# A change to a kernel

A Trainium2 kernel in raw Bass. Each change is traced through the code before it is run; then its result is given, and at the end why.

## The inputs

The reference program's inputs, by name, type and shape:

~~~text
x: float32 [8, 256, 256]
cond_2048: float32 [8, 512]
mask_BxSx1_fk1: float32 [8, 256, 1]
L0_cond_ln_g: float32 [256]
L0_cond_ln_b: float32 [256]
L0_cond_ada_w: float32 [768, 512]
L0_cond_ada_b: float32 [768]
L0_cond_in_proj_w: float32 [1024, 256]
L0_cond_conv_w: float32 [512, 4]
L0_cond_conv_b: float32 [512]
L0_cond_x_proj_w: float32 [96, 512]
L0_cond_dt_proj_w: float32 [512, 64]
L0_cond_dt_proj_b: float32 [512]
L0_cond_A_log: float32 [512, 16]
L0_cond_D_param: float32 [512]
L0_cond_out_proj_w: float32 [256, 512]
L1_cond_ln_w: float32 [256]
L1_cond_ln_b: float32 [256]
L1_cond_Wq: float32 [256, 256]
L1_cond_bq: float32 [256]
L1_cond_Wk: float32 [256, 256]
L1_cond_bk: float32 [256]
L1_cond_Wv: float32 [256, 256]
L1_cond_bv: float32 [256]
L1_cond_W_emb: float32 [512, 512]
L1_cond_b_emb: float32 [512]
L1_cond_ln2_w: float32 [256]
L1_cond_ln2_b: float32 [256]
L1_cond_W_out: float32 [256, 256]
L1_cond_b_out: float32 [256]
~~~

## The kernel

This version passes the check below. Parts that the changes do not touch are left out, as marked.

~~~python
from contextlib import ExitStack
import concourse.bass as bass
from concourse import mybir
F32 = mybir.dt.float32
BF16 = mybir.dt.bfloat16
ALU = mybir.AluOpType
ACT = mybir.ActivationFunctionType
AX = mybir.AxisListType
P = 128
NB, T, D, DI, N = 8, 256, 256, 512, 16
RANK, TAPS, HEADS = 64, 4, 8
DH = D // HEADS
KC = 512 // P
KD = D // P
DC = DI // P
TC = T // P
NQ = 4
UPC = N // NQ
U = DC * UPC
NU = NQ * T
EPS = 1e-5
BIG = 1e37
MASKED = 1e6
DBUF, XBUF = 10, 3
BEHIND = 5
THIRDS = (0, 64, 96)
SPLIT = THIRDS[-1] + 1
ONES_ROW = RANK + 2 * N
NROW = (4 * D + NB * T) // P
COLS = {}
# ... lines 31 to 37 left out
NPAR = _at
FIRST, LAST = -24, NB * U + 26
def due(g, slot):
    b, at = divmod(g - slot, U)
    return b if at == 0 and 0 <= b < NB else None
def by_pool(g):
    return g % U in (5, 9, 13)
def pool_units(g):
    return sum(by_pool(i) for i in range(g))
def dve_units(g):
    return g - pool_units(g)
def summed_after(g):
    return g - 1 if g >= 1 and by_pool(g - 1) else None
def sums_until(g):
    return g + 2 if by_pool(g) else g if g >= 1 and by_pool(g - 1) else g + 1
def due_soon(g, slot):
    if g == U + slot - (3 if slot == -17 else 2):
        return 1
    b = due(g, slot)
    return None if b == 1 else b
def build(nc, a, out):
    ctx = ExitStack()
    with ctx:
        def sb(name, shape):
            return ctx.enter_context(nc.sbuf_tensor(name, shape, F32))
        def sbb(name, shape):
            return ctx.enter_context(nc.sbuf_tensor(name, shape, BF16))
        def ps(name, shape):
            return ctx.enter_context(nc.psum_tensor(name, shape, F32))
        def sem(name):
            return ctx.enter_context(nc.semaphore(name))
# ... lines 69 to 74 left out
        wdt = sb("wdt", [ONES_ROW + 1, DI])
        wo = sb("wo", [P, DC, D])
        wqkvo = sb("wqkvo", [P, 4, KD, D])
        ones3 = sbb("ones3", [SPLIT, T])
        rows3 = sbb("rows3", [SPLIT, 4 * D + NB * T])
# ... lines 80 to 88 left out
        mhalf = sb("mhalf", [P, TC])
# ... lines 90 to 95 left out
        zs = sb("zs", [P, 2, TC, DI])
        xdbl = sb("xdbl", [ONES_ROW + 1, T])
        conv = sb("conv", [P, DC, T])
        vln = conv
        dt, dtu = sb("dt", [P, 2, DC, T]), sb("dtu", [P, 2, DC, T])
        Br, Cr = sb("Br", [P, N, T]), sb("Cr", [P, N, T])
        hs = sb("hs", [P, DBUF, NQ, T])
# ... lines 103 to 119 left out
        ve2, rs2, nb2 = sb("ve2", [P, TC]), sb("rs2", [P, TC]), sb("nb2", [P, TC])
        fin = sb("fin", [P, TC, D])
        gate_dram = nc.dram_tensor("gate_rows", (NB, D), F32, kind="Internal").ap()
        rows_dram = nc.dram_tensor("rows_split", (3, 4 * D + NB * T), BF16, kind="Internal").ap()
        bc_dram = nc.dram_tensor("bc_rows", (2, 2 * N, T), F32, kind="Internal").ap()
        ring = ps("ring", [P, 2, NQ, T])
        YT = ps("YT", [P, TC, P])
        PX = ps("PX", [P, 2, T])
        PY = ps("PY", [P, 2, T])
        PZ = ps("PZ", [P, 2, T])
        staged = hs[:, 5:10].rearrange("p s n t -> p (s n t)")
        adaT = staged[:, 0:3 * KC * D].rearrange("p (k s e) -> p k s e", k=KC, s=3)
        embT = staged[:, 3 * KC * D:5 * KC * D].rearrange("p (k s e) -> p k s e", k=KC, s=2)
# ... lines 133 to 140 left out
        s_pool_const = sem("pool_const")
# ... lines 142 to 161 left out
        s_xz_mm = sem("xz_mm")
        s_conv0_ready = sem("conv0_ready")
        s_tap_done = sem("tap_done")
        s_u_ready = sem("u_ready")
        s_z_ready = sem("z_ready")
# ... lines 167 to 172 left out
        s_vexp_ready = sem("vexp_ready")
        s_vln_ready = sem("vln_ready")
        s_dt_sum = sem("dt_sum")
        s_dtu_ready = sem("dtu_ready")
        s_dt_ready = sem("dt_ready")
        s_da_ready = sem("da_ready")
        s_dbu_ready = sem("dbu_ready")
        s_scan_done = sem("scan_done")
        s_hc_dve = sem("hc_dve")
        s_hc_pool = sem("hc_pool")
        s_y_acc = sem("y_acc")
        s_ygT_ready = sem("ygT_ready")
        s_uD_ready = sem("uD_ready")
# ... lines 186 to 228 left out
        b_loaded, c_loaded = [sem(f"b_loaded{q}") for q in range(UPC)], [sem(f"c_loaded{q}") for q in range(UPC)]
        gate_loaded = [sem(f"gate_loaded{i}") for i in range(2)]
        s_out_stored = sem("out_stored")
        def pcol(name, lo=0, hi=None):
            s, e = COLS[name]
            return par[:, s + lo:(e if hi is None else s + hi)]
        def xz_bank(b, h):
            return (PX, PY, PZ, ring[:, 0, 0:2, :])[h] if b == 0 else PX
        def flat(bank):
            return bank.rearrange("p e t -> p (e t)")
        def over_batches(col):
            return col.unsqueeze(2).to_broadcast([P, col.shape[1], NB])
        block = ctx.enter_context(nc.Block())
        @block.sync
        def _(sp):
            def load_x(b):
                if b >= XBUF:
                    sp.wait_ge(s_x1_ready, b - XBUF + 1)
                sp.dma_start(xg[:, b % XBUF], a["x"][b].rearrange("(c p) d -> p c d", p=P)).then_inc(
                    x_loaded[b % XBUF], 16)
            def broadcast_b(b, q):
                if b >= 1:
                    sp.wait_ge(s_dbu_ready, U * b - UPC + q + 1)
                sp.dma_start(Br[:, NQ * q:NQ * q + NQ],
                             bc_dram[b % 2, NQ * q:NQ * q + NQ].unsqueeze(0).to_broadcast([P, NQ, T])).then_inc(b_loaded[q], 16)
            def broadcast_c(b, q):
                if b >= 1:
                    last = U * b - UPC + q
                    if by_pool(last):
                        sp.wait_ge(s_hc_pool, pool_units(last + 1))
                    else:
                        sp.wait_ge(s_hc_dve, dve_units(last + 1))
                sp.dma_start(Cr[:, NQ * q:NQ * q + NQ],
                             bc_dram[b % 2, N + NQ * q:N + NQ * q + NQ].unsqueeze(0).to_broadcast([P, NQ, T])).then_inc(
                                 c_loaded[q], 16)
            def broadcast_bc(b):
                sp.wait_ge(s_xdbl_ready, b + 1)
                sp.dma_start(bc_dram[b % 2], xdbl[RANK:RANK + 2 * N, :]).then_inc(s_bc_stored, 16)
                sp.wait_ge(s_bc_stored, 16 * (b + 1))
                broadcast_b(b, 0)
                broadcast_b(b, 1)
                broadcast_b(b, 2)
                broadcast_b(b, 3)
                for q in range(UPC):
                    broadcast_c(b, q)
            def load_gate(b):
                if b >= 2:
                    sp.wait_ge(s_gated, b - 1)
                sp.dma_start(gate[:, b % 2, :], gate_dram[b].unsqueeze(0).to_broadcast([P, D])).then_inc(
                    gate_loaded[b % 2], 16)
            def store(b):
                sp.wait_ge(s_fin_ready, b + 1)
                sp.dma_start(out[b].rearrange("(c p) d -> p c d", p=P), fin[:, :, :]).then_inc(s_out_stored, 16)
            def load_seg(tile, src, seg, n, sem):
                sp.dma_start(tile, src[:, seg:seg + n].rearrange("(k p) e -> p k e", p=P)).then_inc(sem, 16)
# ... lines 284 to 291 left out
            sp.dma_start(wxp[:, :, :], a["xp_wT"].rearrange("(k p) e -> p k e", p=P)).then_inc(s_ld_w, 16)
            sp.dma_start(wdt[0:RANK, :], a["dt_wT"]).then_inc(s_ld_w, 16)
            sp.dma_start(wdt[ONES_ROW:ONES_ROW + 1, :], a["dt_b"].unsqueeze(0)).then_inc(s_ld_w, 16)
            load_x(1)
            sp.dma_start(gb8[:, :], a["ada_b"][2 * D:3 * D].unsqueeze(0).to_broadcast([NB, D])).then_inc(s_ld_emb, 16)
            load_seg(adaT[:, :, 2], a["ada_wT"], 2 * D, D, s_ld_emb)
            load_seg(embT[:, :, 0], a["W_emb"], 0, D, s_ld_emb)
# ... lines 299 to 309 left out
            sp.wait_ge(s_split_stored, 32)
            sp.wait_ge(s_pool_const, 8)
            for s, p in enumerate(THIRDS):
                sp.dma_start(rows3[p:p + 1, :], rows_dram[s].unsqueeze(0)).then_inc(s_rows_ready, 16)
            sp.wait_ge(s_gate8_ready, 1)
            sp.dma_start(gate_dram, gate8[:, :]).then_inc(s_gate_stored, 16)
# ... lines 316 to 324 left out
                    load_x(b + 2)
                if b + 1 < NB:
                    load_gate(b + 1)
            sp.wait_ge(s_out_stored, 16 * NB)
        @block.gpsimd
        def _(pool):
            nc.gpsimd.memset(rows3[:, :], 0.0).then_inc(s_pool_const, 1)
            pool.wait_ge(s_pool_const, 1)
            nc.gpsimd.memset(wdt[RANK:ONES_ROW, :], 0.0).then_inc(s_pool_const, 1)
            pool.wait_ge(s_pool_const, 2)
            nc.gpsimd.memset(xdbl[ONES_ROW:ONES_ROW + 1, :], 1.0).then_inc(s_pool_const, 1)
            pool.wait_ge(s_pool_const, 3)
            nc.gpsimd.memset(mhalf[:, :], -0.5).then_inc(s_pool_const, 1)
            pool.wait_ge(s_pool_const, 4)
            nc.gpsimd.memset(ones3[:, :], 0.0).then_inc(s_pool_const, 1)
            for i, p in enumerate(THIRDS):
                pool.wait_ge(s_pool_const, 5 + i)
                nc.gpsimd.memset(ones3[p:p + 1, :], 1.0).then_inc(s_pool_const, 1)
            pool.wait_ge(s_pool_const, 8)
            def rstd(ready, b, mv, ve, rs, nb, ve_sem, rs_sem, nbp_sem):
                pool.wait_ge(ready, 2 * TC * (b + 1))
                nc.gpsimd.tensor_scalar(ve[:, :], mv[:, :, 1], EPS, None, ALU.add).then_inc(ve_sem, 1)
                pool.wait_ge(ve_sem, b + 1)
                nc.gpsimd.tensor_tensor(rs[:, :], ve[:, :], mhalf[:, :], ALU.pow).then_inc(rs_sem, 1)
                pool.wait_ge(rs_sem, 2 * b + 1)
                nc.gpsimd.tensor_tensor(nb[:, :], mv[:, :, 0], rs[:, :], ALU.mult).then_inc(nbp_sem, 1)
                pool.wait_ge(nbp_sem, b + 1)
                nc.gpsimd.tensor_scalar(nb[:, :], nb[:, :], -1.0, None, ALU.mult).then_inc(rs_sem, 1)
            def rstd0(b):
                if b >= 1:
                    pool.wait_ge(s_xhat_ready, TC * b)
                rstd(s_st0_ready, b, mv0, ve0, rs0, nb0, s_ve0_ready, s_rs0_ready, s_nbp0)
            def softplus_sum(b, h):
                pool.wait_ge(s_vln_ready, 2 * b + h + 1)
                half = slice(2 * h, 2 * h + 2)
                nc.gpsimd.tensor_tensor(dt[:, b % 2, half], dt[:, b % 2, half], vln[:, half], ALU.add).then_inc(
                    s_dt_sum, 1)
                pool.wait_ge(s_dt_sum, 2 * b + h + 1)
                nc.gpsimd.tensor_tensor(dtu[:, b % 2, half], dt[:, b % 2, half], u[:, b % 2, half],
                                        ALU.mult).then_inc(s_dtu_ready, 1)
                pool.wait_ge(s_dtu_ready, 2 * b + h + 1)
                nc.gpsimd.memset(dt[:, b % 2, half, 0:1], BIG).then_inc(s_dt_ready, 1)
            def softplus_0(b):
                softplus_sum(b, 0)
            def softplus_1(b):
                softplus_sum(b, 1)
            def inputs_of(b, i):
                g, dc, q = U * b + i, i // UPC, i % UPC
                if g == 5:
                    pool.wait_ge(s_emb_mm, 2)
                if dc == 0:
                    pool.wait_ge(b_loaded[q], 16 * (b + 1))
                if g >= DBUF:
                    pool.wait_ge(s_y_acc, sums_until(g - DBUF))
                nc.gpsimd.tensor_tensor(
                    hs[:, g % DBUF], dtu[:, b % 2, dc, :].unsqueeze(1).to_broadcast([P, NQ, T]),
                    Br[:, NQ * q:NQ * q + NQ, :], ALU.mult).then_inc(s_dbu_ready, 1)
            def states_times_c(b, i):
                g, q = U * b + i, i % UPC
                pool.wait_ge(s_scan_done, g + 1)
                if i < 2 * UPC:
                    pool.wait_ge(c_loaded[q], 16 * (b + 1))
                nc.gpsimd.tensor_tensor(hs[:, g % DBUF], hs[:, g % DBUF], Cr[:, NQ * q:NQ * q + NQ, :],
                                        ALU.mult).then_inc(s_hc_pool, 1)
            def residual(b):
                pool.wait_ge(s_gated, b + 1)
                nc.gpsimd.tensor_tensor(x1[:, b % 2], x1[:, b % 2], xg[:, b % XBUF], ALU.add).then_inc(s_x1_ready, 1)
            def rstd1(b):
                if b >= 1:
                    pool.wait_ge(s_xh_ready, TC * b)
                rstd(s_st1_ready, b, mv1, ve1, rs1, nb1, s_ve1_ready, s_rs1_ready, s_nbp1)
            def rstd2(b):
                if b >= 1:
                    pool.wait_ge(s_yh_ready, TC * b)
                rstd(s_st2_ready, b, mv2, ve2, rs2, nb2, s_ve2_ready, s_rs2_ready, s_nbp2)
            for g in range(FIRST, LAST):
                if 0 <= g < NB * U:
                    inputs_of(g // U, g % U)
                if 0 <= g - BEHIND < NB * U and by_pool(g - BEHIND):
                    states_times_c((g - BEHIND) // U, (g - BEHIND) % U)
                for slot, step in ((-17, rstd0), (-1, softplus_0), (1, softplus_1), (26, residual), (28, rstd1),
                                   (40, rstd2)):
                    b = due(g, slot)
                    if b is not None:
                        step(b)
        @block.scalar
        def _(act):
            def setup():
                act.wait_ge(s_ld_par, 32)
                nc.scalar.activation(cT[:, :, :], cT[:, :, :], ACT.Silu).then_inc(s_sc_ready, 1)
                nc.scalar.activation(Aneg[:, :], pcol("A_log"), ACT.Exp).then_inc(s_aexp_ready, 1)
            def normalize(dst, src, rs, nb, ready):
                for c in range(TC):
                    nc.scalar.activation(dst[:, c, :], src[:, c, :], ACT.Identity, bias=nb[:, c:c + 1],
                                         scale=rs[:, c:c + 1]).then_inc(ready, 1)
            def normalize0(b):
                act.wait_ge(s_rs0_ready, 2 * b + 2)
                if b >= 1:
                    act.wait_ge(s_xT_mm, b)
                normalize(xhat, xg[:, b % XBUF], rs0, nb0, s_xhat_ready)
            def modulated(b):
                act.wait_ge(s_xT_mm, b + 1)
                if b == 0:
                    act.wait_ge(s_m0_ready, 2 * KD)
                for k in range(KD):
                    nc.scalar.activation(xnT[:, k, :], PX[:, k, :], ACT.Identity, bias=m0b[:, k, b:b + 1],
                                         scale=m0s[:, k, b:b + 1]).then_inc(s_xn_ready, 1)
            def conv_last_tap(b, h):
                act.wait_ge(s_xz_mm, 4 * b + h + 1)
                if b >= 1:
                    act.wait_ge(s_dt_sum, 2 * b)
                for e in range(2):
                    dc = 2 * h + e
                    nc.scalar.activation(conv[:, dc, :], xz_bank(b, h)[:, e, :], ACT.Identity, bias=pcol("conv_b", dc, dc + 1),
                                         scale=pcol("conv_w", TAPS * dc + 3, TAPS * dc + 4)).then_inc(s_conv0_ready, 1)
            def copy_z(b):
                act.wait_ge(s_xz_mm, 4 * b + 3)
                if b >= 2:
                    act.wait_ge(s_ygT_ready, DC * (b - 1))
                nc.scalar.activation(zs[:, b % 2, 0, :], flat(xz_bank(b, 2)), ACT.Copy).then_inc(s_z_ready, 1)
            def silu_z(b):
                act.wait_ge(s_z_ready, 3 * b + 1)
                nc.scalar.activation(zs[:, b % 2, 0, :], zs[:, b % 2, 0, :], ACT.Silu).then_inc(s_z_ready, 1)
                act.wait_ge(s_xz_mm, 4 * b + 4)
                nc.scalar.activation(zs[:, b % 2, 1, :], flat(xz_bank(b, 3)), ACT.Silu).then_inc(s_z_ready, 1)
            def silu_u(b):
                act.wait_ge(s_tap_done, 3 * DC * (b + 1))
                if b >= 2:
                    act.wait_ge(s_uD_ready, DC * (b - 1))
                nc.scalar.activation(u[:, b % 2], conv[:, :, :], ACT.Silu).then_inc(s_u_ready, 1)
            def copy_xdbl(b):
                act.wait_ge(s_xp_mm, b + 1)
                if b >= 1:
                    act.wait_ge(s_bc_stored, 16 * b)
                nc.scalar.activation(xdbl[0:ONES_ROW, :], PX[0:ONES_ROW, 0, :], ACT.Copy).then_inc(s_xdbl_ready, 1)
            def softplus_parts(b, h):
                half = slice(2 * h, 2 * h + 2)
                act.wait_ge(s_dt_mm, 2 * b + h + 1)
                if b >= 2:
                    act.wait_ge(s_da_ready, U * (b - 1))
                    act.wait_ge(s_dtu_ready, 2 * (b - 1))
                nc.scalar.activation(dt[:, b % 2, half], PX[:, :, :], ACT.Relu).then_inc(s_vpos_ready, 1)
                act.wait_ge(s_u_ready, b + 1)
                nc.scalar.activation(vln[:, half], PX[:, :, :], ACT.Abs).then_inc(s_vabs_ready, 1)
                act.wait_ge(s_vabs_ready, 2 * b + h + 1)
                nc.scalar.activation(vln[:, half], vln[:, half], ACT.Exp, scale=-1.0).then_inc(s_vexp_ready, 1)
                act.wait_ge(s_vexp_ready, 2 * b + h + 1)
                nc.scalar.activation(vln[:, half], vln[:, half], ACT.Ln, bias=1.0).then_inc(s_vln_ready, 1)
            def skip_term(b, dc):
                if DC * b + dc >= 2:
                    act.wait_ge(s_uD_added, DC * b + dc - 1)
                nc.scalar.activation(uD[:, dc % 2, :], u[:, b % 2, dc, :], ACT.Copy,
                                     scale=pcol("D_par", dc, dc + 1)).then_inc(s_uD_ready, 1)
            def decays(b, i):
                g, dc, q = U * b + i, i // UPC, i % UPC
                if i % (U // 2) == 0:
                    act.wait_ge(s_dt_ready, 2 * b + i // (U // 2) + 1)
                if g == 0:
                    act.wait_ge(s_aneg_ready, 1)
# ... lines 484 to 493 left out
            def copy_yg(b):
                for h, bank in ((0, PZ), (1, PY)):
                    act.wait_ge(s_yback_mm, 2 * b + h + 1)
                    if b >= 1:
                        act.wait_ge(s_out_mm, b)
                    nc.scalar.activation(yg[:, 2 * h:2 * h + 2, :], bank[:, :, :], ACT.Copy).then_inc(s_yg_ready, 1)
            def normalize1(b):
                act.wait_ge(s_rs1_ready, 2 * b + 2)
                if b >= 1:
                    act.wait_ge(s_yT_mm, b)
                normalize(xh, x1[:, b % 2], rs1, nb1, s_xh_ready)
            def normalize2(b):
                act.wait_ge(s_rs2_ready, 2 * b + 2)
                act.wait_ge(s_x1T_mm, b + 1)
                normalize(xh, yq, rs2, nb2, s_yh_ready)
            def norm1(b):
                act.wait_ge(s_x1T_mm, b + 1)
                if b >= 1:
                    act.wait_ge(s_o_mm, b)
                for k in range(KD):
                    nc.scalar.activation(xT[:, k, :], PZ[:, k, :], ACT.Identity, bias=pcol("ln1_b", k, k + 1),
                                         scale=pcol("ln1_w", k, k + 1)).then_inc(s_xT_ready, 1)
            def exp_qk(b):
                act.wait_ge(s_qsub_ready, b + 1)
                nc.scalar.activation(qe[:, :, :], qe[:, :, :], ACT.Exp).then_inc(s_qe_ready, 1)
                act.wait_ge(s_kmax_ready, b + 1)
                for k in range(KD):
                    nc.scalar.activation(ke[:, k, :], PZ[:, k, :], ACT.Exp, bias=kmax[:, k:k + 1],
                                         accum_out=ksum[:, k:k + 1]).then_inc(s_ke_ready, 1)
            def mask_v(b):
                act.wait_ge(s_v_mm, b + 1)
                for c in range(TC):
                    nc.scalar.activation(vm[:, c, :], PY[:, c, :], ACT.Copy,
                                         scale=pcol("mask", TC * b + c, TC * b + c + 1)).then_inc(s_v_ready, 1)
            def copy_qT(b):
                act.wait_ge(s_qT_mm, b + 1)
                nc.scalar.activation(qT[:, :, :], PZ[:, :, :], ACT.Copy).then_inc(s_qT_ready, 1)
            def copy_kT(b):
                act.wait_ge(s_kT_mm, b + 1)
                nc.scalar.activation(kT[:, :, :], PY[:, :, :], ACT.Copy).then_inc(s_kT_ready, 1)
            def silu_h(b):
                act.wait_ge(s_yT_mm, b + 1)
                act.wait_ge(s_emb_ready, 1 + 3 * KD)
                for k in range(KD):
                    nc.scalar.activation(xT[:, k, :], PZ[:, k, :], ACT.Silu, bias=m1b[:, k, b:b + 1],
                                         scale=m1s[:, k, b:b + 1]).then_inc(s_hT_ready, 1)
            def conv_last_tap_0(b):
                conv_last_tap(b, 0)
            def conv_last_tap_1(b):
                conv_last_tap(b, 1)
            def softplus_parts_0(b):
                softplus_parts(b, 0)
            def softplus_parts_1(b):
                softplus_parts(b, 1)
            def silus(b):
                if b == 0:
                    silu_u(b)
                if b < NB:
                    silu_z(b)
                if 1 <= b < NB:
                    silu_u(b)
                if b >= 3:
                    silu_h(b - 3)
                nc.scalar.preload_act_table_set("natural_log_exp_and_others")
            setup()
            for g in range(FIRST, LAST):
                if 0 <= g < NB * U:
                    decays(g // U, g % U)
                for dc in range(DC):
                    b = due(g, UPC * dc - 2)
                    if b is not None:
                        skip_term(b, dc)
                for slot, step in ((-17, normalize0), (-16, modulated), (-15, conv_last_tap_0), (-14, conv_last_tap_1),
                                   (-11, copy_z), (-6, copy_xdbl), (-5, softplus_parts_0), (-3, softplus_parts_1),
                                   (19, copy_yg), (25, normalize1), (26, norm1), (30, exp_qk), (31, mask_v), (32, copy_qT),
                                   (33, copy_kT), (38, normalize2)):
                    b = (due_soon if step in (normalize0, modulated) else due)(g, slot)
                    if b is not None:
                        step(b)
                if (g + 9) % U == 0 and 0 <= (g + 9) // U < NB + 3:
                    silus((g + 9) // U)
        @block.vector
        def _(dve):
            V = nc.vector
            def stats(b, src, st, mv, ready):
                for c in range(TC):
                    V.bn_stats(st[:, c, :], src[:, c, :]).then_inc(ready, 1)
                for c in range(TC):
                    dve.wait_ge(ready, 2 * TC * b + TC)
                    V.bn_aggr(mv[:, c, :], st[:, c, :]).then_inc(ready, 1)
            def stats0(b):
                dve.wait_ge(x_loaded[b % XBUF], 16 * (b // XBUF + 1))
                if b >= 1:
                    dve.wait_ge(s_ve0_ready, b)
                stats(b, xg[:, b % XBUF], st0, mv0, s_st0_ready)
            def conv_taps(b, h):
                dve.wait_ge(s_conv0_ready, DC * b + 2 * h + 2)
                for s in range(1, TAPS):
                    for e in range(2):
                        dc = 2 * h + e
                        if s > 1:
                            dve.wait_ge(s_tap_done, 3 * DC * b + 6 * h + 2 * (s - 2) + e + 1)
                        w = pcol("conv_w", TAPS * dc + 3 - s, TAPS * dc + 4 - s)
                        V.scalar_tensor_tensor(conv[:, dc, s:], xz_bank(b, h)[:, e, 0:T - s], w, conv[:, dc, s:], ALU.mult,
                                               ALU.add).then_inc(s_tap_done, 1)
            def scan_unit(b, i):
                g = U * b + i
                q = i % UPC
                dve.wait_ge(s_da_ready, g + 1)
                dve.wait_ge(s_dbu_ready, g + 1)
                driven = hs[:, g % DBUF].rearrange("p n t -> p (n t)")
                decays = ring[:, g % 2].rearrange("p n t -> p (n t)")
                V.tensor_tensor_scan(driven if by_pool(g) else decays, decays, driven, 0.0, ALU.mult, ALU.add).then_inc(
                    s_scan_done, 1)
                if by_pool(g):
                    return
                dve.wait_ge(s_scan_done, g + 1)
                if i < 2 * UPC:
                    dve.wait_ge(c_loaded[q], 16 * (b + 1))
                V.tensor_tensor(hs[:, g % DBUF], ring[:, g % 2], Cr[:, NQ * q:NQ * q + NQ, :], ALU.mult).then_inc(s_hc_dve, 1)
            def gate_y(b, dc):
                dve.wait_ge(s_y_acc, U * b + UPC * (dc + 1))
                dve.wait_ge(s_z_ready, 3 * b + 3)
                if b >= 1:
                    dve.wait_ge(s_yback_mm, 2 * b)
                V.tensor_tensor(ygT[:, :, P * dc:P * dc + P], YT[:, :, :], zs[:, b % 2, :, P * dc:P * dc + P],
                                ALU.mult).then_inc(s_ygT_ready, 1)
            def gate_x(b):
                dve.wait_ge(s_out_mm, b + 1)
                dve.wait_ge(gate_loaded[b % 2], 16 * (b // 2 + 1))
                if b >= 2:
                    dve.wait_ge(s_fin_ready, b - 1)
                V.tensor_tensor(x1[:, b % 2], PY[:, :, :], gate[:, b % 2, :].unsqueeze(1).to_broadcast([P, TC, D]),
                                ALU.mult).then_inc(s_gated, 1)
            def stats1(b):
                dve.wait_ge(s_x1_ready, b + 1)
                stats(b, x1[:, b % 2], st1, mv1, s_st1_ready)
            def max_qk(b):
                dve.wait_ge(s_q_mm, b + 1)
                heads = PY[:, :, :].rearrange("p c (h e) -> p (c h) e", h=HEADS)
                V.tensor_reduce(qmax[:, :, :].rearrange("p c h -> p (c h)"), heads, AX.X,
                                ALU.max).then_inc(s_qmax_ready, 1)
                dve.wait_ge(s_k_mm, b + 1)
                V.tensor_reduce(kmax[:, :], PZ[:, :, :], AX.X, ALU.max, negate=True).then_inc(s_kmax_ready, 1)
                dve.wait_ge(s_qmax_ready, b + 1)
                V.tensor_tensor(qe[:, :, :].rearrange("p c (h e) -> p (c h) e", h=HEADS), heads,
                                qmax[:, :, :].rearrange("p c h -> p (c h)").unsqueeze(2).to_broadcast(
                                    [P, TC * HEADS, DH]), ALU.subtract).then_inc(s_qsub_ready, 1)
            def sum_k(b):
                dve.wait_ge(s_ke_ready, KD * (b + 1))
                V.reciprocal(rk[:, :], ksum[:, :]).then_inc(s_krec_ready, 1)
            def head_blocks(b):
                dve.wait_ge(s_att_mm, b + 1)
                dve.wait_ge(s_krec_ready, b + 1)
                for k in range(KD):
                    V.scalar_tensor_tensor(att[:, k, :], PZ[:, 0, P * k:P * k + P], rk[:, k:k + 1], blockmask[:, :],
                                           ALU.mult, ALU.mult).then_inc(s_att_ready, 1)
                V.reciprocal(rq[:, :, :].rearrange("p c h -> p (c h)"), PZ[:, 1, 0:TC * HEADS]).then_inc(s_qrec_ready, 1)
            def normalize_q(b):
                dve.wait_ge(s_y_mm, b + 1)
                dve.wait_ge(s_qrec_ready, b + 1)
                dve.wait_ge(s_qT_mm, b + 1)
                V.tensor_tensor(yq[:, :, :].rearrange("p c (h e) -> p (c h) e", h=HEADS),
                                PY[:, :, :].rearrange("p c (h e) -> p (c h) e", h=HEADS),
                                rq[:, :, :].rearrange("p c h -> p (c h)").unsqueeze(2).to_broadcast(
                                    [P, TC * HEADS, DH]), ALU.mult).then_inc(s_yq_ready, 1)
            def stats2(b):
                dve.wait_ge(s_yq_ready, b + 1)
                stats(b, yq, st2, mv2, s_st2_ready)
            def finish(b):
                dve.wait_ge(s_o_mm, b + 1)
                if b >= 1:
                    dve.wait_ge(s_out_stored, 16 * b)
                V.tensor_tensor(fin[:, :, :], PY[:, :, :], x1[:, b % 2], ALU.add).then_inc(s_fin_ready, 1)
            def setup_rows():
                lo, n = COLS["bias_rows"][0], NROW
                V.tensor_scalar(par[:, lo + 4 * D // P:lo + n], par[:, lo + 4 * D // P:lo + n], -1.0, MASKED, ALU.add,
                                ALU.mult).then_inc(s_split_step, 1)
                dve.wait_ge(s_split_step, 1)
                V.tensor_copy(parts[:, 0, :], par[:, lo:lo + n]).then_inc(s_split_step, 1)
# ... lines 674 to 681 left out
            def setup():
                dve.wait_ge(s_aexp_ready, 1)
                V.tensor_scalar(Aneg[:, :], Aneg[:, :], -1.0, -1e-30, ALU.mult, ALU.min).then_inc(s_aneg_ready, 1)
                setup_rows()
                dve.wait_ge(s_mod_mm, 1)
                pm = PX[:, 0, 0:2 * KD * NB].rearrange("p (j b) -> p j b", b=NB)
                V.tensor_tensor(mods[:, 0:2 * KD, :], pm, over_batches(pcol("ada_b")), ALU.add).then_inc(s_mod_ready, 1)
                dve.wait_ge(s_mod_ready, 1)
                for k in range(KD):
                    for dst, w in ((m0s, "ln_g"), (m0b, "ln_b")):
                        V.tensor_scalar(dst[:, k, :], mods[:, KD + k, :], 1.0, pcol(w, k, k + 1), ALU.add,
                                        ALU.mult).then_inc(s_mod_ready, 1)
                dve.wait_ge(s_mod_ready, 1 + 2 * KD)
                for k in range(KD):
                    V.tensor_tensor(m0b[:, k, :], m0b[:, k, :], mods[:, k, :], ALU.add).then_inc(s_m0_ready, 2)
            def setup_gate8():
                dve.wait_ge(s_emb_mm, 1)
                V.tensor_tensor(gate8[:, :], PY[0:NB, 0, :], gb8[:, :], ALU.add).then_inc(s_gate8_ready, 1)
            def add_emb_bias():
                dve.wait_ge(s_emb_mm, 2)
                pm = PZ[:, 0, 0:2 * KD * NB].rearrange("p (j b) -> p j b", b=NB)
                V.tensor_tensor(mods[:, 2 * KD:4 * KD, :], pm, over_batches(pcol("emb_b")),
                                ALU.add).then_inc(s_emb_ready, 1)
                dve.wait_ge(s_emb_ready, 1)
                for k in range(KD):
                    for dst, w in ((m1s, "ln2_w"), (m1b, "ln2_b")):
                        V.tensor_scalar(dst[:, k, :], mods[:, 2 * KD + k, :], 1.0, pcol(w, k, k + 1), ALU.add,
                                        ALU.mult).then_inc(s_emb_ready, 1)
                dve.wait_ge(s_emb_ready, 1 + 2 * KD)
                for k in range(KD):
                    V.tensor_tensor(m1b[:, k, :], m1b[:, k, :], mods[:, 3 * KD + k, :], ALU.add).then_inc(s_emb_ready, 1)
            def conv_taps_0(b):
                conv_taps(b, 0)
            def conv_taps_1(b):
                conv_taps(b, 1)
            for g in range(FIRST, LAST):
                if 0 <= g < NB * U:
                    scan_unit(g // U, g % U)
                for dc in range(DC):
                    b = due(g, UPC * (dc + 1))
                    if b is not None:
                        gate_y(b, dc)
                for slot, step in ((-23, stats0), (-16, conv_taps_0), (-14, conv_taps_1), (21, gate_x),
                                   (22, stats1), (27, max_qk), (29, sum_k), (32, head_blocks), (33, normalize_q),
                                   (34, stats2), (40, finish)):
# ... lines 727 to 731 left out
                for at, step in ((3, setup_gate8), (8, add_emb_bias)):
                    if g == at:
                        step()
        @block.tensor
        def _(pe):
            M = nc.tensor.matmul
            def transposes(dst, src):
                for k in range(2):
                    for c in range(2):
                        ins = nc.tensor.transpose(dst[:, k, P * c:P * c + P], src[:, c, P * k:P * k + P], ident[:, :])
                return ins
            def setup_mods(pm, w, lo):
                for j in range(2 * KD):
                    for k in range(KC):
                        ins = M(pm[:, j, :], w[:, k, lo + j // KD, P * (j % KD):P * (j % KD) + P], cT[:, k, :],
                                start=(k == 0), stop=(k == KC - 1))
                return ins
            def setup_ada():
                pe.wait_ge(s_sc_ready, 1)
                pe.wait_ge(s_ld_ada, 32)
                pm = PX[:, 0, 0:2 * KD * NB].rearrange("p (j b) -> p j b", b=NB)
                setup_mods(pm, adaT, 0).then_inc(s_mod_mm, 1)
            def setup_emb():
                pe.wait_ge(s_ld_emb, 64)
                pe.wait_ge(s_z_ready, 3)
                pe.wait_ge(s_tap_done, 3 * DC)
                for k in range(KC):
                    ins = M(PY[0:NB, 0, :], cT[:, k, :], adaT[:, k, 2], start=(k == 0), stop=(k == KC - 1))
                ins.then_inc(s_emb_mm, 1)
                pm = PZ[:, 0, 0:2 * KD * NB].rearrange("p (j b) -> p j b", b=NB)
                setup_mods(pm, embT, 0).then_inc(s_emb_mm, 1)
            def transpose_x(b):
                pe.wait_ge(s_xhat_ready, TC * (b + 1))
                if b == 0:
                    pe.wait_ge(s_ld_ident, 16)
                    pe.wait_ge(s_mod_ready, 1)
                if b >= 1:
                    pe.wait_ge(s_vabs_ready, 2 * b)
                transposes(PX, xhat).then_inc(s_xT_mm, 1)
            def in_proj(b, h):
                if h == 0:
                    pe.wait_ge(s_xn_ready, KD * (b + 1))
                if b == 0:
                    if h == 0:
                        pe.wait_ge(s_ld_win, 16)
                    if h == 2:
                        pe.wait_ge(s_ld_win2, 16)
                elif h == 0:
                    pass
                elif h <= 2:
                    pe.wait_ge(s_tap_done, 3 * DC * b + 6 * h)
                else:
                    pe.wait_ge(s_z_ready, 3 * b + 1)
                if h < 2:
                    for e in range(2):
                        lo = P * (2 * h + e)
                        for k in range(KD):
                            ins = M(xz_bank(b, h)[:, e, :], win[:, k, lo:lo + P], xnT[:, k, :], start=(k == 0),
                                    stop=(k == KD - 1))
                else:
                    c = h - 2
                    for k in range(KD):
                        ins = M(flat(xz_bank(b, h)), xnT[:, k, P * c:P * c + P], win[:, k, DI:2 * DI], start=(k == 0),
                                stop=(k == KD - 1))
                ins.then_inc(s_xz_mm, 1)
            def x_proj(b):
                if b >= 1:
                    pe.wait_ge(s_z_ready, 3 * b + 3)
                pe.wait_ge(s_u_ready, b + 1)
                if b == 0:
                    pe.wait_ge(s_ld_w, 48)
                    pe.wait_ge(s_pool_const, 8)
                for k in range(DC):
                    ins = M(PX[0:RANK + 2 * N, 0, :], wxp[:, k, :], u[:, b % 2, k, :], start=(k == 0),
                            stop=(k == DC - 1))
                ins.then_inc(s_xp_mm, 1)
            def dt_proj(b, h):
                if h == 0:
                    pe.wait_ge(s_xdbl_ready, b + 1)
                else:
                    pe.wait_ge(s_vabs_ready, 2 * b + 1)
                for e in range(2):
                    lo = P * (2 * h + e)
                    ins = M(PX[:, e, :], wdt[:, lo:lo + P], xdbl[:, :], start=True, stop=True)
                ins.then_inc(s_dt_mm, 1)
            def sum_states(b, i):
                g, dc, q = U * b + i, i // UPC, i % UPC
                if by_pool(g):
                    pe.wait_ge(s_hc_pool, pool_units(g + 1))
                else:
                    pe.wait_ge(s_hc_dve, dve_units(g + 1))
                if q == 0:
                    pe.wait_ge(s_uD_ready, DC * b + dc + 1)
                    if DC * b + dc >= 1:
                        pe.wait_ge(s_ygT_ready, DC * b + dc)
                    for c in range(TC):
                        ins = M(YT[:, c, :], uD[:, dc % 2, P * c:P * c + P], ident[:, :], is_transpose=True,
                                start=(c == 0), stop=False, skip_group_check=True)
                    ins.then_inc(s_uD_added, 1)
                for j in range(NQ):
                    for c in range(TC):
                        ins = M(YT[:, c, :], hs[:, g % DBUF, j, P * c:P * c + P], ident[:, :], is_transpose=True,
                                start=False, stop=(q == UPC - 1 and j == NQ - 1 and c == TC - 1),
                                skip_group_check=True)
                ins.then_inc(s_y_acc, 1)
            def transpose_back(b):
                pe.wait_ge(s_ygT_ready, DC * (b + 1))
                if b == 0:
                    pe.wait_ge(s_gate8_ready, 1)
# ... lines 841 to 850 left out
            def out_proj(b):
                if b == 0:
                    pe.wait_ge(s_ld_post, 16 * 6)
                    pe.wait_ge(s_rows_ready, 48)
                pe.wait_ge(s_yg_ready, 2 * (b + 1))
                for c in range(TC):
                    for k in range(DC):
                        ins = M(PY[:, c, :], yg[:, k, P * c:P * c + P], wo[:, k, :], start=(k == 0),
                                stop=(k == DC - 1))
                ins.then_inc(s_out_mm, 1)
            def transpose_x1(b):
                pe.wait_ge(s_xh_ready, TC * (b + 1))
                pe.wait_ge(s_yg_ready, 2 * b + 1)
                if b >= 1:
                    pe.wait_ge(s_hT_ready, KD * b)
                transposes(PZ, xh).then_inc(s_x1T_mm, 1)
            def rows(dst, w):
                M(dst[:, :, :], ones3[:, 0:P], rows3[:, D * w:D * w + D].unsqueeze(1).to_broadcast([SPLIT, TC, D]), start=True,
                  stop=False, skip_group_check=True)
                for c in range(TC):
                    for k in range(KD):
                        ins = M(dst[:, c, :], xT[:, k, P * c:P * c + P], wqkvo[:, w, k, :], start=False,
                                stop=(k == KD - 1), skip_group_check=True)
                return ins
# ... lines 875 to 886 left out
            def v_rows(b):
                pe.wait_ge(s_qsub_ready, b + 1)
                rows(PY, 2).then_inc(s_v_mm, 1)
            def transpose_qk(b):
                pe.wait_ge(s_qe_ready, b + 1)
                pe.wait_ge(s_ke_ready, KD * (b + 1))
                transposes(PZ, qe).then_inc(s_qT_mm, 1)
                pe.wait_ge(s_v_ready, TC * (b + 1))
                transposes(PY, ke).then_inc(s_kT_mm, 1)
# ... lines 896 to 908 left out
            def q_times_att(b):
                pe.wait_ge(s_att_ready, KD * (b + 1))
                for c in range(TC):
                    for h in range(KD):
                        ins = M(PY[:, c, P * h:P * h + P], qT[:, h, P * c:P * c + P], att[:, h, :], start=True,
                                stop=True)
                ins.then_inc(s_y_mm, 1)
            def transpose_y(b):
                pe.wait_ge(s_yh_ready, TC * (b + 1))
                pe.wait_ge(s_yg_ready, 2 * min(b + 2, NB) - 1)
                transposes(PZ, xh).then_inc(s_yT_mm, 1)
            def output(b):
                pe.wait_ge(s_hT_ready, KD * (b + 1))
                pe.wait_ge(s_gated, min(b + 2, NB))
                rows(PY, 3).then_inc(s_o_mm, 1)
            def in_proj_0(b):
                in_proj(b, 0)
            def in_proj_1(b):
                in_proj(b, 1)
            def in_proj_2(b):
                in_proj(b, 2)
            def in_proj_3(b):
                in_proj(b, 3)
            def dt_proj_0(b):
                dt_proj(b, 0)
            def dt_proj_1(b):
                dt_proj(b, 1)
# ... lines 936 to 951 left out
def kernel(x, cond_2048, mask_BxSx1_fk1, L0_cond_ln_g, L0_cond_ln_b, L0_cond_ada_w, L0_cond_ada_b, L0_cond_in_proj_w,
# ... lines 953 to 959 left out
    def cols(v):
        v = np.asarray(v)
        v = v.reshape(v.shape[0] // P, P, -1)
        return v.transpose(1, 0, 2).reshape(P, -1)
# ... lines 964 to 980 left out
    aps = {k: nc.dram_tensor(f"in_{k}", v.shape, mybir.dt.from_np(v.dtype), kind="ExternalInput").ap()
           for k, v in arrays.items()}
    out = nc.dram_tensor("out", (NB, T, D), F32, kind="ExternalOutput").ap()
# ... lines 984 to 987 left out
~~~

## The check

Each version is built for the chip and then run in the instruction-level simulator with its race detector on. The run must end, and the outputs must be finite and agree with the reference within bounds. A version can fail by a data race, a semaphore race, a deadlock, NaN or inf, wrong values, a read of memory that it has not written, or a refusal by the build. The simulator fills memory that was never written with NaN and refuses most reads of bytes that still belong to an earlier tile.

## Change 1, to the kernel above

~~~diff
--- before.py
+++ after.py
@@ -51,7 +51,7 @@
 def sums_until(g):
     return g + 2 if by_pool(g) else g if g >= 1 and by_pool(g - 1) else g + 1
 def due_soon(g, slot):
-    if g == U + slot - (3 if slot == -17 else 2):
+    if g == U + slot - 4:
         return 1
     b = due(g, slot)
     return None if b == 1 else b
@@ -123,7 +123,8 @@
         rows_dram = nc.dram_tensor("rows_split", (3, 4 * D + NB * T), BF16, kind="Internal").ap()
         bc_dram = nc.dram_tensor("bc_rows", (2, 2 * N, T), F32, kind="Internal").ap()
         ring = ps("ring", [P, 2, NQ, T])
-        YT = ps("YT", [P, TC, P])
+        sums = ps("sums", [P, 2 * TC, P])
+        YT, spare = sums[:, 0:TC, :], sums[:, TC:2 * TC, :]
         PX = ps("PX", [P, 2, T])
         PY = ps("PY", [P, 2, T])
         PZ = ps("PZ", [P, 2, T])
@@ -176,6 +177,7 @@
         s_dtu_ready = sem("dtu_ready")
         s_dt_ready = sem("dt_ready")
         s_da_ready = sem("da_ready")
+        s_dbu_first = sem("dbu_first")
         s_dbu_ready = sem("dbu_ready")
         s_scan_done = sem("scan_done")
         s_hc_dve = sem("hc_dve")
@@ -248,7 +250,7 @@
                     x_loaded[b % XBUF], 16)
             def broadcast_b(b, q):
                 if b >= 1:
-                    sp.wait_ge(s_dbu_ready, U * b - UPC + q + 1)
+                    sp.wait_ge(s_dbu_ready, U * b - UPC + q)
                 sp.dma_start(Br[:, NQ * q:NQ * q + NQ],
                              bc_dram[b % 2, NQ * q:NQ * q + NQ].unsqueeze(0).to_broadcast([P, NQ, T])).then_inc(b_loaded[q], 16)
             def broadcast_c(b, q):
@@ -328,18 +330,18 @@
             sp.wait_ge(s_out_stored, 16 * NB)
         @block.gpsimd
         def _(pool):
-            nc.gpsimd.memset(rows3[:, :], 0.0).then_inc(s_pool_const, 1)
-            pool.wait_ge(s_pool_const, 1)
-            nc.gpsimd.memset(wdt[RANK:ONES_ROW, :], 0.0).then_inc(s_pool_const, 1)
-            pool.wait_ge(s_pool_const, 2)
-            nc.gpsimd.memset(xdbl[ONES_ROW:ONES_ROW + 1, :], 1.0).then_inc(s_pool_const, 1)
-            pool.wait_ge(s_pool_const, 3)
-            nc.gpsimd.memset(mhalf[:, :], -0.5).then_inc(s_pool_const, 1)
-            pool.wait_ge(s_pool_const, 4)
             nc.gpsimd.memset(ones3[:, :], 0.0).then_inc(s_pool_const, 1)
             for i, p in enumerate(THIRDS):
-                pool.wait_ge(s_pool_const, 5 + i)
+                pool.wait_ge(s_pool_const, 1 + i)
                 nc.gpsimd.memset(ones3[p:p + 1, :], 1.0).then_inc(s_pool_const, 1)
+            pool.wait_ge(s_pool_const, 4)
+            nc.gpsimd.memset(mhalf[:, :], -0.5).then_inc(s_pool_const, 1)
+            pool.wait_ge(s_pool_const, 5)
+            nc.gpsimd.memset(wdt[RANK:ONES_ROW, :], 0.0).then_inc(s_pool_const, 1)
+            pool.wait_ge(s_pool_const, 6)
+            nc.gpsimd.memset(xdbl[ONES_ROW:ONES_ROW + 1, :], 1.0).then_inc(s_pool_const, 1)
+            pool.wait_ge(s_pool_const, 7)
+            nc.gpsimd.memset(rows3[:, :], 0.0).then_inc(s_pool_const, 1)
             pool.wait_ge(s_pool_const, 8)
             def rstd(ready, b, mv, ve, rs, nb, ve_sem, rs_sem, nbp_sem):
                 pool.wait_ge(ready, 2 * TC * (b + 1))
@@ -365,11 +367,17 @@
                 pool.wait_ge(s_dtu_ready, 2 * b + h + 1)
                 nc.gpsimd.memset(dt[:, b % 2, half, 0:1], BIG).then_inc(s_dt_ready, 1)
             def softplus_0(b):
-                softplus_sum(b, 0)
+                if b >= 1:
+                    softplus_sum(b, 0)
             def softplus_1(b):
                 softplus_sum(b, 1)
             def inputs_of(b, i):
                 g, dc, q = U * b + i, i // UPC, i % UPC
+                if g == 0:
+                    return
+                if g == 1:
+                    pool.wait_ge(s_dtu_ready, 1)
+                    pool.wait_ge(s_dt_ready, 1)
                 if g == 5:
                     pool.wait_ge(s_emb_mm, 2)
                 if dc == 0:
@@ -402,7 +410,7 @@
                     inputs_of(g // U, g % U)
                 if 0 <= g - BEHIND < NB * U and by_pool(g - BEHIND):
                     states_times_c((g - BEHIND) // U, (g - BEHIND) % U)
-                for slot, step in ((-17, rstd0), (-1, softplus_0), (1, softplus_1), (26, residual), (28, rstd1),
+                for slot, step in ((-17, rstd0), (-1, softplus_0), (3, softplus_1), (26, residual), (28, rstd1),
                                    (40, rstd2)):
                     b = due(g, slot)
                     if b is not None:
@@ -432,19 +440,26 @@
             def conv_last_tap(b, h):
                 act.wait_ge(s_xz_mm, 4 * b + h + 1)
                 if b >= 1:
-                    act.wait_ge(s_dt_sum, 2 * b)
+                    act.wait_ge(s_dt_sum, 2 * b - 1 + h)
                 for e in range(2):
                     dc = 2 * h + e
                     nc.scalar.activation(conv[:, dc, :], xz_bank(b, h)[:, e, :], ACT.Identity, bias=pcol("conv_b", dc, dc + 1),
                                          scale=pcol("conv_w", TAPS * dc + 3, TAPS * dc + 4)).then_inc(s_conv0_ready, 1)
             def copy_z(b):
+                if b == 0:
+                    return
                 act.wait_ge(s_xz_mm, 4 * b + 3)
                 if b >= 2:
                     act.wait_ge(s_ygT_ready, DC * (b - 1))
                 nc.scalar.activation(zs[:, b % 2, 0, :], flat(xz_bank(b, 2)), ACT.Copy).then_inc(s_z_ready, 1)
-            def silu_z(b):
-                act.wait_ge(s_z_ready, 3 * b + 1)
-                nc.scalar.activation(zs[:, b % 2, 0, :], zs[:, b % 2, 0, :], ACT.Silu).then_inc(s_z_ready, 1)
+            def silu_z_first(b):
+                if b == 0:
+                    act.wait_ge(s_xz_mm, 3)
+                    nc.scalar.activation(zs[:, 0, 0, :], flat(PZ), ACT.Silu).then_inc(s_z_ready, 2)
+                else:
+                    act.wait_ge(s_z_ready, 3 * b + 1)
+                    nc.scalar.activation(zs[:, b % 2, 0, :], zs[:, b % 2, 0, :], ACT.Silu).then_inc(s_z_ready, 1)
+            def silu_z_second(b):
                 act.wait_ge(s_xz_mm, 4 * b + 4)
                 nc.scalar.activation(zs[:, b % 2, 1, :], flat(xz_bank(b, 3)), ACT.Silu).then_inc(s_z_ready, 1)
             def silu_u(b):
@@ -466,6 +481,10 @@
                 nc.scalar.activation(dt[:, b % 2, half], PX[:, :, :], ACT.Relu).then_inc(s_vpos_ready, 1)
                 act.wait_ge(s_u_ready, b + 1)
                 nc.scalar.activation(vln[:, half], PX[:, :, :], ACT.Abs).then_inc(s_vabs_ready, 1)
+                if (b, h) != (0, 1):
+                    softplus_log(b, h)
+            def softplus_log(b, h):
+                half = slice(2 * h, 2 * h + 2)
                 act.wait_ge(s_vabs_ready, 2 * b + h + 1)
                 nc.scalar.activation(vln[:, half], vln[:, half], ACT.Exp, scale=-1.0).then_inc(s_vexp_ready, 1)
                 act.wait_ge(s_vexp_ready, 2 * b + h + 1)
@@ -546,10 +565,12 @@
             def softplus_parts_1(b):
                 softplus_parts(b, 1)
             def silus(b):
+                if b < NB:
+                    silu_z_first(b)
                 if b == 0:
                     silu_u(b)
                 if b < NB:
-                    silu_z(b)
+                    silu_z_second(b)
                 if 1 <= b < NB:
                     silu_u(b)
                 if b >= 3:
@@ -567,9 +588,11 @@
                                    (-11, copy_z), (-6, copy_xdbl), (-5, softplus_parts_0), (-3, softplus_parts_1),
                                    (19, copy_yg), (25, normalize1), (26, norm1), (30, exp_qk), (31, mask_v), (32, copy_qT),
                                    (33, copy_kT), (38, normalize2)):
-                    b = (due_soon if step in (normalize0, modulated) else due)(g, slot)
+                    b = (due_soon if step is normalize0 else due)(g, slot)
                     if b is not None:
                         step(b)
+                if g == 1:
+                    softplus_log(0, 1)
                 if (g + 9) % U == 0 and 0 <= (g + 9) // U < NB + 3:
                     silus((g + 9) // U)
         @block.vector
@@ -587,20 +610,34 @@
                     dve.wait_ge(s_ve0_ready, b)
                 stats(b, xg[:, b % XBUF], st0, mv0, s_st0_ready)
             def conv_taps(b, h):
-                dve.wait_ge(s_conv0_ready, DC * b + 2 * h + 2)
                 for s in range(1, TAPS):
                     for e in range(2):
                         dc = 2 * h + e
-                        if s > 1:
+                        if s == 1:
+                            dve.wait_ge(s_conv0_ready, DC * b + dc + 1)
+                        else:
                             dve.wait_ge(s_tap_done, 3 * DC * b + 6 * h + 2 * (s - 2) + e + 1)
                         w = pcol("conv_w", TAPS * dc + 3 - s, TAPS * dc + 4 - s)
                         V.scalar_tensor_tensor(conv[:, dc, s:], xz_bank(b, h)[:, e, 0:T - s], w, conv[:, dc, s:], ALU.mult,
                                                ALU.add).then_inc(s_tap_done, 1)
+            def first_inputs():
+                dve.wait_ge(s_vln_ready, 1)
+                V.tensor_tensor(dt[:, 0, 0:2], dt[:, 0, 0:2], vln[:, 0:2], ALU.add).then_inc(s_dt_sum, 1)
+                dve.wait_ge(s_dt_sum, 1)
+                V.tensor_tensor(dtu[:, 0, 0:2], dt[:, 0, 0:2], u[:, 0, 0:2], ALU.mult).then_inc(s_dtu_ready, 1)
+                dve.wait_ge(s_dtu_ready, 1)
+                V.memset(dt[:, 0, 0:2, 0:1], BIG).then_inc(s_dt_ready, 1)
+                dve.wait_ge(b_loaded[0], 16)
+                V.tensor_tensor(hs[:, 0], dtu[:, 0, 0, :].unsqueeze(1).to_broadcast([P, NQ, T]), Br[:, 0:NQ, :],
+                                ALU.mult).then_inc(s_dbu_first, 1)
             def scan_unit(b, i):
                 g = U * b + i
                 q = i % UPC
                 dve.wait_ge(s_da_ready, g + 1)
-                dve.wait_ge(s_dbu_ready, g + 1)
+                if g == 0:
+                    dve.wait_ge(s_dbu_first, 1)
+                else:
+                    dve.wait_ge(s_dbu_ready, g)
                 driven = hs[:, g % DBUF].rearrange("p n t -> p (n t)")
                 decays = ring[:, g % 2].rearrange("p n t -> p (n t)")
                 V.tensor_tensor_scan(driven if by_pool(g) else decays, decays, driven, 0.0, ALU.mult, ALU.add).then_inc(
@@ -715,6 +752,8 @@
             def conv_taps_1(b):
                 conv_taps(b, 1)
             for g in range(FIRST, LAST):
+                if g == 0:
+                    first_inputs()
                 if 0 <= g < NB * U:
                     scan_unit(g // U, g % U)
                 for dc in range(DC):
@@ -735,6 +774,9 @@
         @block.tensor
         def _(pe):
             M = nc.tensor.matmul
+            def keep_on(n, first=False):
+                for i in range(n):
+                    M(spare, ones3[:, 0:P], ones3[:, :], start=first and i == 0, stop=False, skip_group_check=True)
             def transposes(dst, src):
                 for k in range(2):
                     for c in range(2):
@@ -747,10 +789,13 @@
                                 start=(k == 0), stop=(k == KC - 1))
                 return ins
             def setup_ada():
+                pe.wait_ge(s_pool_const, 4)
+                keep_on(40, True)
                 pe.wait_ge(s_sc_ready, 1)
                 pe.wait_ge(s_ld_ada, 32)
                 pm = PX[:, 0, 0:2 * KD * NB].rearrange("p (j b) -> p j b", b=NB)
                 setup_mods(pm, adaT, 0).then_inc(s_mod_mm, 1)
+                keep_on(4)
             def setup_emb():
                 pe.wait_ge(s_ld_emb, 64)
                 pe.wait_ge(s_z_ready, 3)
@@ -768,6 +813,8 @@
                 if b >= 1:
                     pe.wait_ge(s_vabs_ready, 2 * b)
                 transposes(PX, xhat).then_inc(s_xT_mm, 1)
+                if b == 0:
+                    keep_on(8)
             def in_proj(b, h):
                 if h == 0:
                     pe.wait_ge(s_xn_ready, KD * (b + 1))
@@ -794,6 +841,8 @@
                         ins = M(flat(xz_bank(b, h)), xnT[:, k, P * c:P * c + P], win[:, k, DI:2 * DI], start=(k == 0),
                                 stop=(k == KD - 1))
                 ins.then_inc(s_xz_mm, 1)
+                if b == 0 and h == 3:
+                    keep_on(12)
             def x_proj(b):
                 if b >= 1:
                     pe.wait_ge(s_z_ready, 3 * b + 3)
@@ -814,6 +863,8 @@
                     lo = P * (2 * h + e)
                     ins = M(PX[:, e, :], wdt[:, lo:lo + P], xdbl[:, :], start=True, stop=True)
                 ins.then_inc(s_dt_mm, 1)
+                if b == 0:
+                    keep_on(8)
             def sum_states(b, i):
                 g, dc, q = U * b + i, i // UPC, i % UPC
                 if by_pool(g):
~~~

### Trace

1. The diff, hunk by hunk.
- `due_soon`: now used for `normalize0` only; batch 1 fires at g = 16-17-4 = -5 (was -4). `modulated(1)` moves from -2 to 0.
- PSUM `sums` [P,4,128] fp32; `YT` is rows 0:2, `spare` rows 2:4.
- New semaphore `s_dbu_first`; `s_dbu_ready` counts drop by one in `broadcast_b` and `scan_unit`.
- Pool memsets reordered: `ones3` first (counts 1 to 4), then `mhalf` 5, `wdt` 6, `xdbl` 7, `rows3` 8.
- Pool skips `softplus_sum(0,0)` and unit 0; `softplus_1` moves to slot 3.
- ACT: `conv_last_tap` waits `2*b-1+h`; `copy_z(0)` dropped; `silu_z` split; `softplus_log(0,1)` deferred to g=1.
- DVE: per-dc wait in `conv_taps`; new `first_inputs`.
- PE: `keep_on` matmuls into `spare` before and after the setup matmuls and after batch-0 steps.

2. PSUM space and operands. `ring` is 2*4*256*4 = 8192 bytes, `sums` 4*128*4 = 2048, `PX`, `PY`, `PZ` 2048 each: 16384 bytes, exactly the 16 KiB of a partition, eight banks. `keep_on` takes lhsT `ones3[:, 0:P]` [97,128] and rhs `ones3` [97,256], both bf16 in SBUF, and writes 256 fp32 columns inside one bank. `pe.wait_ge(s_pool_const, 4)` covers the four `ones3` memsets, each chained by a wait. Legal and written.

3. Can `spare` disturb `YT`, its bank mate? The only `start=True` in `keep_on` is the first of the 40. The calls after it accumulate on set bits until `sum_states(0,0)` clears the bank. The last call follows `dt_proj(0,1)`. `gate_y(0,0)` reads `YT` after `s_y_acc >= 4`. The PE loop is left out; by the ACT slots (-5, -3) `dt_proj(0,*)` feed unit 0 and later units. The Trainium skill, page "PSUM — Partial Sum Buffer", states that matmuls start and complete in program order. `dt_proj(0,1)` stands ahead of the sums only if the hidden loop puts it there, so this stays open at low risk; `spare` is never read.

4. `s_dbu_ready` counts. Pool unit g (g ≥ 1) now brings the count to g. `scan_unit` waits g: correct for g=1, 64, 127. `broadcast_b(1,0)` waits 16-4+0 = 12, which is unit 12, the last reader of `Br[:,0:4]` in batch 0. The DVE read of `Br[:,0:4]` in `first_inputs`: Pool unit 10 waits `s_y_acc >= sums_until(0)` = 1, which follows `s_hc_dve`, the scan of unit 0 and `s_dbu_first`. Unit 12 follows that wait on the Pool queue. Covered.

5. `first_inputs`. It waits `s_vln_ready >= 1`; the Relu into `dt` precedes Abs, Exp, Ln on ACT, as it did for the Pool reader. `u` is covered by `act.wait_ge(s_u_ready, b + 1)` ahead of Abs. The last product reads `dtu` after `dve.wait_ge(s_dtu_ready, 1)`. `hs[:,0]` is outside `staged` (slots 5 to 9). Pool unit 1 waits `s_dtu_ready`, `s_dt_ready` ≥ 1 and `b_loaded[1]`; unit 4 reads `Br[:,0:4]` without its own load wait, and `b_loaded[0]` is not waited for by Pool. The DVE waits on it only after the `s_dt_ready` increment.

6. Follow that: is unit 4's read of `Br[:, 0:4]` ordered after the DMA? `inputs_of(0,0)` now returns before `pool.wait_ge(b_loaded[q], 16)`. Unit 4 has dc=1, q=0, g<10: no wait of its own. Pool waits before it: `s_dtu_ready`, `s_dt_ready` ≥ 1, `b_loaded[1..3]`, `rstd0(1)` at g=-1, and `softplus_sum(0,1)` at g=3 with `pool.wait_ge(s_vln_ready, 2)`. Whether `b_loaded[1..3]` help is not settled here: the Trainium skill, page "DMA: Bandwidth & Descriptors", says completion is not FIFO per issuing engine. Next is `s_vln_ready >= 2`, raised by `softplus_log(0,1)`, which ACT issues at g=1 after `decays(0,1)`. `decays` writes `ring[:, g % 2]`; its tail is left out. Units 0 and 1 use fresh ring slots, and the printed waits of `decays(0,0)` are `s_dt_ready >= 1` and `s_aneg_ready`. `s_dt_ready` = 1 comes from the memset issued before `dve.wait_ge(b_loaded[0], 16)`. So ACT up to g=1 learns nothing of `b_loaded[0]` from printed lines.

7. Other ACT waits before g=1's `softplus_log`. `skip_term(0,0)` at g=-2: none. `normalize0(1)` at -5: `s_rs0_ready >= 4`, `s_xT_mm >= 1`. `modulated(1)` at g=0: `s_xT_mm >= 2`, from `transpose_x(1)`, which waits `s_xhat_ready` and `s_vabs_ready >= 2`. `conv_last_tap(1,0)` at g = 16-15 = 1: `s_xz_mm >= 5` and `s_dt_sum >= 1`. `in_proj(1,0)` waits `s_xn_ready`. If the hidden PE loop places `sum_states(0,0)` before `in_proj(1,0)`, PE has waited `s_hc_dve >= 1`, which follows `s_dbu_first` and would close the gap. That order is left out. It cannot be read from the printed lines, but `in_proj(1,0)` must precede `conv_taps(1,0)`, which DVE issues at g = 16-16 = 0, right after `scan_unit(0,0)`.

8. A nearer question: `normalize0(1)` at ACT g=-5 waits `s_rs0_ready >= 4`. `rstd0(1)` runs on Pool at g = 16-17 = -1, ahead of `softplus_0` in the tuple. It needs `s_xhat_ready >= 2` and `stats0(1)` (slot -23, g=-7 if by `due`). In ACT's tuple `normalize0` comes before `softplus_parts_0` at g=-5; Pool's `rstd0(1)` needs nothing from those. DVE reaches `stats0(1)` after `conv_taps(0,*)`. No cycle.

9. `conv_last_tap(1,0)` at ACT g=1 waits `s_dt_sum >= 1` (DVE) and writes `conv[:,0:2]`, read as `vln[:,0:2]` by that add. `conv_last_tap(1,1)` at g=2 waits 2, from Pool g=3, which needs `softplus_log(0,1)` at ACT g=1: issued earlier. For b=2, h=0 it waits 3 = `softplus_sum(1,0)`; ACT g=17, Pool g=15. h=1 waits 4, Pool g=19; Pool units up to 19 need `s_y_acc` for unit 9, which needs decays up to 10, earlier than ACT g=18. The counts match. Cross-engine increments of `s_dt_sum`, `s_dtu_ready`, `s_dt_ready`: Pool's second follows its waits at unit 1, so the order is fixed.

10. DVE `conv_taps(1,0)` at g=0 waits `s_conv0_ready >= 5`, from ACT g=1, after `decays(0,1)`; `scan_unit(0,1)` comes later. `conv_taps(1,1)` at g=2 needs ACT g=2, which needs Pool g=3: units 1 to 3 wait only on loads. `decays(0,2)` precedes it and needs ring slot 0 freed by DVE g=0. No cycle.

11. `s_z_ready`: b=0 gives 2 then 1, total 3; `copy_z(1)` brings 4. Waits 3, `3*b+1`, `3*b+3` hold. `silu_z_first(0)` reads `PZ` after `s_xz_mm >= 3`; `setup_emb` rewrites `PZ` after `s_z_ready >= 3`. `mhalf`, `wdt`, `xdbl`, `rows3` are covered by waits for 8.

12. Weighing. Space, counts and cycles close. The access left open is Pool unit 4 reading `Br[:, 0:4]` against the DMA of `broadcast_b(0,0)`: the diff removed Pool's `b_loaded[0]` wait, and no printed Pool wait for `b_loaded[0]` restores the order. Only the hidden PE order could, as far as this trace looked. The sums lag the scans, while `in_proj(1,0)` is needed by DVE g=0, so a sum ahead of it is unlikely. Unit 5's `s_emb_mm` wait and later waits come too late. The bank sharing of `spare` is a lesser possibility of the same class. The forecast is a data race on `Br`.

Verdict before the run: it fails with a data race (chance of passing: 22 in 100).

### Result

The version failed with a data race.

~~~text
PsumBankConflict: PSUM bank conflict (core 0): DVE READ(PX) and the earlier Activation READ(PX) both use PSUM bank 5, partitions 0-31, and nothing orders them: the earlier instruction is Activation instruction #8 and engine DVE is only synchronized with Activation instructions through #7.
Prior Instruction I-957 : ACT Activation out=[dt.float32@conv_set+256:[[1024, 128], [1, 256]]] in=[dt.float32@PX_set+256:[[512, 128], [1, 256]], dt.float32@par_set+81:[[148, 128], [1, 1]], dt.float32@par_set+71:[[148, 128], [1, 1]], 0] func=ActivationFunctionType.Identity  update:S[conv0_ready]++1
Current Instruction I-2344 : DVE TensorScalarPtr wait:S[conv0_ready]>=1 out=[dt.float32@conv_set+1:[[1024, 128], [1, 255]]] in=[dt.float32@PX_set:[[512, 128], [1, 255]], dt.float32@par_set+66:[[148, 128], [1, 1]], dt.float32@conv_set+1:[[1024, 128], [1, 255]]] op0=AluOpType.mult reverse0=False op1=AluOpType.add reverse1=False apply_transpose=False is_tensor_scalar_addr=False is_scalar_tensor_tensor=True is_tensor_tensor_scan=False negate_second_output=False  update:S[tap_done]++1
~~~

## Trying a fix

The message names PSUM bank 5, which holds PX. ACT instruction #8, I-957, reads PX+256 into conv+256, so it is e=1 of `conv_last_tap(0, 0)`. DVE's I-2344 reads PX+0 after `S[conv0_ready]>=1`, which covers only ACT's e=0, #7. Both halves `xz_bank(b, h)[:, e, :]` share one bank, so disjoint columns do not help. The change set this off with `DC * b + dc + 1` in place of `DC * b + 2 * h + 2`. A repair can put both ACT reads before the first tap, for every batch and half; the same wait serves them all. Apart from this, steps 5 and 6 hold: Pool unit 4 reads `Br[:, 0:4]` without a wait on `b_loaded[0]`, lost with the early return for unit 0. The guard of the load waits can be made to admit unit 4.

~~~diff
--- before.py
+++ after.py
@@ -381,5 +381,5 @@
                 if g == 5:
                     pool.wait_ge(s_emb_mm, 2)
-                if dc == 0:
+                if dc == 0 or g == 4:
                     pool.wait_ge(b_loaded[q], 16 * (b + 1))
                 if g >= DBUF:
@@ -615,5 +615,5 @@
                         dc = 2 * h + e
                         if s == 1:
-                            dve.wait_ge(s_conv0_ready, DC * b + dc + 1)
+                            dve.wait_ge(s_conv0_ready, DC * b + 2 * h + 2)
                         else:
                             dve.wait_ge(s_tap_done, 3 * DC * b + 6 * h + 2 * (s - 2) + e + 1)
~~~

With the pair's full count, no tap reads the bank before both ACT reads have ended. ACT raises that count without needing DVE's taps of the same half, so no cycle arises. Unit 4 waits for `b_loaded[0]` at 16; the next increment needs Pool's count 12, so it comes later. No space changes. The remaining risk is the left-out PE order: the `spare` writes against `YT`, and the moved batch 1 steps. A pass is likelier than not. Chance of passing: 77 in 100.

The patched version passed the check.

The run confirms that the pair's count ends the reported conflict and that the build is clean under the check; the patched version was not run on a chip. The second hunk, in `conv_taps`, cures the fault and gives up the per-`dc` overlap there. The first hunk, `g == 4`, was not tested alone and is not proven: left-out lines may already order that read. "steps 5 and 6 hold" is too wide: step 6's "fresh ring slots" is false.

## Why change 1 failed

The deciding rule is in the Trainium skill, page "PSUM — Partial Sum Buffer": two engines may not use one bank × quadrant at once, reads against reads and disjoint columns included. The original kernel kept it with `dve.wait_ge(s_conv0_ready, DC * b + 2 * h + 2)` ahead of the taps.

A chip can be harmed: that page reports `PSUM_COLLISION`, status 1004, and mostly wrong data for colliding readers when the accesses overlap (not run for this kernel).

The trace in hindsight. The forecast of a data race was right, but by a wrong cause. Step 1 listed the "per-dc wait in `conv_taps`"; step 10 computed its value (5 for b = 1) for cycles only, and no step tested the bank that the two halves of `PX` share. Step 6 is false in "Units 0 and 1 use fresh ring slots": `xz_bank(0, 3)` is `ring[:, 0, 0:2, :]`, which `in_proj(0, 3)` writes and `silu_z_second(0)` reads before unit 0. Step 10 is false in "units 1 to 3 wait only on loads": unit 1 also waits for `s_dtu_ready` and `s_dt_ready`, which `first_inputs` raises earlier on DVE, so no cycle follows from it.

Step 12 is false in "a data race on `Br`" as the forecast of this run: the reported pair is on `PX`. Its "Only the hidden PE order could" is not shown, since the tail of `decays` is also left out. Its "counts ... close" passes over the `s_conv0_ready` count, which was too low for the bank.

The patched version adds a `b_loaded[0]` wait for unit 4, so its pass does not tell whether `Br` raced without it. `spare` is unchanged there and the checker did not object to it. Steps 3, 6, 7, 8, 10 and 12 rested on left-out lines or a guess.

To carry over. When a wait is narrowed from a whole PSUM tile to one slice of it, check whether another engine still reads or writes a different slice of the same 2 KiB bank on the same partitions; two reads collide as well.
